# A change to a kernel

A Trainium2 kernel in raw Bass. Each change is traced through the code before it is run; then its result is given, and at the end why.

## The inputs

From the reference program:

~~~python
kernel_name = 'mk_adaln_d1_jaxref_r8_b1b5b4'
~~~

The reference program's inputs, by name, type and shape:

~~~text
L0_attn_x: float32 [4, 1024, 128]
L0_attn_ln_gamma: float32 [128]
L0_attn_ln_beta: float32 [128]
L0_attn_W_in: float32 [512, 128]
L0_attn_conv_w: float32 [256, 1, 4]
L0_attn_conv_b: float32 [256]
L0_attn_W_out: float32 [128, 256]
L0_attn_A: float32 [16, 16]
L0_attn_Bm: float32 [16, 256]
L0_attn_Cm: float32 [16, 256]
L0_ffn_router_w1: float32 [128, 128]
L0_ffn_router_w2: float32 [128, 16]
L0_ffn_w1: float32 [16, 128, 256]
L0_ffn_w2: float32 [16, 128, 256]
L0_ffn_w3: float32 [16, 256, 128]
L0_c: float32 [4, 128]
L0_wmod: float32 [128, 768]
~~~

## The kernel

This version passes the check below. Parts that the changes do not touch are left out, as marked.

~~~python
from contextlib import ExitStack
import concourse.bass as bass
from concourse import mybir
# ... lines 4 to 9 stand in the diff
STEPS = 8
LN_EPS = 1e-5
CAPACITY = 32
CONV_TAPS = 4
LOWEST = -3.4028234e38
class Order:
    def __init__(self, eng, sem):
        self.eng, self.sem, self.at = eng, sem, 0
    def after(self, ins):
        self.at += 1
        ins.then_inc(self.sem, 1)
        self.eng.wait_ge(self.sem, self.at)
def adaln_block(nc, x, vectors, w_mod, w_in_t, w_in_x, w_out_t, a_pair, c_m, b_m_t, router_w1,
                router_w2, w1, w2, w3, out):
    B, L, D = x.shape
    CH = L // STEPS
    INNER = w_in_t.shape[1] // 2
    M = INNER // P
    S = a_pair.shape[0]
    E, _, DFF = w1.shape
    FH = DFF // P
    G = 4
    NG = E // G
    HALF = STEPS // 2
    W = HALF * CH
    UNITS = 2 * B
    SLOTS = 8
    PAD = (STEPS - 1) * S
# ... lines 38 to 43 left out
    with ExitStack() as ctx:
        def sb(name, shape, dt=F32):
            return ctx.enter_context(nc.sbuf_tensor(name, shape, dt))
        def sem(name):
            return ctx.enter_context(nc.semaphore(name))
        bank = [ctx.enter_context(nc.psum_tensor(f"bank{i}", [P, W], F32)) for i in range(8)]
        ident = sb("ident", [P, P])
        ones = sb("ones", [P, P])
        minus_half = sb("minus_half", [P, STEPS])
        batch_row = sb("batch_row", [P, NG, B])
        select_last = sb("select_last", [S, P])
# ... lines 55 to 60 left out
        win_x = sb("win_x", [P, M, D])
        wout_t = sb("wout_t", [P, M, D])
        apair = sb("apair", [S, 2, S])
# ... lines 64 to 70 stand in the diff
        scale_a = sb("scale_a", [P, B, D])
        gates = sb("gates", [P, B, 2 * D])
        mod_b = sb("mod_b", [P, 2, B])
        wout_g = sb("wout_g", [P, B, M, D])
        powers = sb("powers", [S, 3, (STEPS + 1) * S])
        plain = sb("plain", [S, 3, 4, S])
        bin_w = sb("bin_w", [S, D])
        into_pad = sb("into_pad", [P, PAD + P])
        last_pad = sb("last_pad", [P, 2, PAD + P])
# ... lines 80 to 85 left out
        xs = sb("xs", [P, B, STEPS, D])
        hs = sb("hs", [P, B, STEPS, D])
        xhat = sb("xhat", [P, STEPS, D])
        xn = sb("xn", [P, STEPS, D])
        xn_t = sb("xn_t", [P, 2, STEPS, CH])
        u = sb("u", [P, M, STEPS, CH + 1])
        conv = sb("conv", [P, M, B, STEPS * CH])
# ... lines 93 to 100 left out
        xhat3 = sb("xhat3", [P, 2, HALF, D])
        h2_t = sb("h2_t", [P, 2, W])
        routed = xs
# ... lines 104 to 120 stand in the diff
        den = sb("den", [P, 1])
        rden = sb("rden", [P, 1])
        w_top = sb("w_top", [P, CAPACITY])
        slot_at = sb("slot_at", [P, 2, NG * B])
        slot_row = sb("slot_row", [P, NG * B], U32)
# ... lines 126 to 136 left out
        onehot, _ = over(conv, 0, BF16, NG, B, STEPS * CH)
# ... lines 138 to 143 left out
        parts, at = over(gate_z, at, BF16, NG, 3, B, D)
        in_x = [sem(f"in_x{b}") for b in range(B)]
        in_vec, in_wmod, in_win, in_winx, in_wout, in_a, in_bm = (
            sem(n) for n in ("in_vec", "in_wmod", "in_win", "in_winx", "in_wout", "in_a", "in_bm"))
        in_c, in_r1, in_r2 = sem("in_c"), sem("in_r1"), sem("in_r2")
        in_expert = [sem(f"in_expert{i}") for i in range(SLOTS)]
        const_ready = sem("const_ready")
        pool_order, dve_order, act_order = sem("pool_order"), sem("dve_order"), sem("act_order")
# ... lines 152 to 155 left out
        mod_ready = sem("mod_ready")
        gates_ready = sem("gates_ready")
        wout_ready = sem("wout_ready")
        pow_mm, pow_ready = sem("pow_mm"), sem("pow_ready")
        var_ready, rstd_ready = sem("var_ready"), sem("rstd_ready")
        xhat_ready, h_ready, xn_ready = sem("xhat_ready"), sem("h_ready"), sem("xn_ready")
        base_ready = sem("base_ready")
        tr_done, xnt_ready = sem("tr_done"), sem("xnt_ready")
        xz_mm, u_ready, xz_read = sem("xz_mm"), sem("u_ready"), sem("xz_read")
        scan_in = sem("scan_in")
        conv_done, silu_done = sem("conv_done"), sem("silu_done")
# ... lines 167 to 169 left out
        out_mm, x1_ready = sem("out_mm"), sem("x1_ready")
        xhat3_ready, stored = sem("xhat3_ready"), [sem("stored0"), sem("stored1")]
# ... lines 172 to 177 stand in the diff
        picked_in = [sem(f"picked_in{g}") for g in range(NG)]
# ... lines 179 to 181 left out
        hi_ready, mid_ready, lo_ready, rest_ready = (
            sem("hi_ready"), sem("mid_ready"), sem("lo_ready"), sem("rest_ready"))
        onehot_ready = sem("onehot_ready")
        scatter_mm, final_ready = sem("scatter_mm"), sem("final_ready")
        out_stored = sem("out_stored")
        tr_bank = bank[0:2]
# ... lines 188 to 196 stand in the diff
            sp.dma_start(vec[:, :], vectors).then_inc(in_vec, 16)
            sp.dma_start(xs[:, 0], x_rows[0]).then_inc(in_x[0], 16)
            sp.dma_start(wmod[:, :], w_mod).then_inc(in_wmod, 16)
            sp.dma_start(apair[:, :, :], a_pair).then_inc(in_a, 16)
# ... lines 201 to 204 left out
            for b in range(2, B):
                sp.dma_start(xs[:, b], x_rows[b]).then_inc(in_x[b], 16)
            sp.dma_start(wout_t[:, :, :], w_out_t).then_inc(in_wout, 16)
            sp.dma_start(r1[:, :], router_w1).then_inc(in_r1, 16)
# ... lines 209 to 215 stand in the diff
                sp.dma_start(experts[:, s, DFF:2 * DFF], w2[e]).then_inc(in_expert[s], 16)
                sp.dma_start(experts[:, s, 2 * DFF:].rearrange("p (f d) -> p f d", f=FH), w3[e]).then_inc(
# ... lines 218 to 237 left out
        def _(pool):
            order = Order(pool, pool_order)
            order.after(pool.memset(ident[:, :], 0.0))
            pool.affine_select(out=ident[:, :], in_=ident[:, :], compare_op=ALU.not_equal, fill=1.0, base=0,
                               pattern=[[-1, P]], channel_multiplier=1).then_inc(const_ready, 1)
            pool.memset(minus_half[:, :], -0.5).then_inc(const_ready, 1)
            def power(kind, b, j0, n, count):
# ... lines 245 to 285 stand in the diff
            pool.wait_ge(stored[0], 16 * B)
            pool.wait_ge(stored[1], 16 * B)
            for t in range(NG * B):
# ... lines 289 to 292 left out
            for g in range(NG):
                pool.wait_ge(hi_ready, g + 1)
                pool.tensor_tensor(rest, value, parts[:, g, 0], ALU.subtract).then_inc(rest_ready, 1)
                pool.wait_ge(mid_ready, g + 1)
# ... lines 297 to 304 stand in the diff
                act.activation(shift_a[:, b, :], xz_bank[b][:, 0:D], ACT.Copy).then_inc(mod_ready, 1)
            act.wait_ge(mod_mm, B + 1)
# ... lines 307 to 319 stand in the diff
                        act.wait_ge(xz_mm, 8 * (b - 1))
                    act.activation(xn_t[:, b % 2, hf * HALF:(hf + 1) * HALF, :], tr_bank[hf][:, :],
                                   ACT.Identity, scale=gamma, bias=beta).then_inc(xnt_ready, 1)
                n = 8 * b
                for hf in range(2):
# ... lines 325 to 332 stand in the diff
                        act.activation(conv[:, m, b, hf * W:(hf + 1) * W], src[:, :], ACT.Identity,
                                       scale=conv_w[:, CONV_TAPS * m + 3:CONV_TAPS * m + 4],
                                       bias=conv_b[:, m:m + 1]).then_inc(xz_read, 1)
                for hf in range(2):
                    for m in range(M):
                        n += 1
# ... lines 339 to 350 stand in the diff
                act.activation(h2_t[:, hf, :], tr3_bank[:, :], ACT.Identity, scale=mod_b[:, 1, b:b + 1],
                               bias=mod_b[:, 0, b:b + 1]).then_inc(h2_ready, 1)
                act.wait_ge(router_mm, k + 1)
                act.wait_ge(base_ready, B)
# ... lines 355 to 371 stand in the diff
                    act.wait_ge(ffn_mm, G * (g - 1))
# ... lines 373 to 377 left out
            def part(g, i):
                if i == 0:
                    act.wait_ge(value_ready, g + 1)
                    act.activation(parts[:, g, 0], value, ACT.Copy).then_inc(hi_ready, 1)
                elif i == 1:
                    act.wait_ge(rest_ready, 2 * g + 1)
                    act.activation(parts[:, g, 1], rest, ACT.Copy).then_inc(mid_ready, 1)
                else:
                    act.wait_ge(rest_ready, 2 * g + 2)
                    act.activation(parts[:, g, 2], rest, ACT.Copy).then_inc(lo_ready, 1)
            chosen_norm(0)
            for e in range(E):
                g, q = e // G, e % G
                act.wait_ge(ffn_mm, e + 1)
                if e >= 2:
# ... lines 393 to 402 stand in the diff
        def _(pe):
# ... lines 404 to 408 left out
                          stop=True).then_inc(mod_mm, 1)
# ... lines 410 to 439 stand in the diff
                    pe.wait_ge(xn_ready, 2 * b + hf + 1)
# ... lines 441 to 447 left out
                for part in range(2):
                    for hf in range(2):
                        pe.wait_ge(xnt_ready, 2 * b + hf + 1)
                        for m in range(M):
# ... lines 452 to 456 left out
                            pe.matmul(xz_bank[n % 4][:, :], win_t[:, part * INNER + m * P:part * INNER + (m + 1) * P],
                                      xn_t[:, b % 2, hf * HALF:(hf + 1) * HALF, :], start=True, stop=True
                                      ).then_inc(xz_mm, 1)
# ... lines 460 to 470 stand in the diff
                ins = pe.matmul(small_bank[:, 0:B * 16], last_pad[:, 0, PAD - S * i:PAD - S * i + P],
# ... lines 472 to 507 left out
            for n in range(UNITS + 2):
                if n < UNITS:
# ... lines 510 to 514 left out
                    for m in range(M):
                        for k in range(HALF):
                            ins = pe.matmul(sc_bank[m][:, k * CH:(k + 1) * CH],
# ... lines 518 to 531 stand in the diff
                    pe.wait_ge(y_ready, 2 * (k1 + 1))
# ... lines 533 to 535 left out
                    for k in range(HALF):
                        for m in range(M):
                            ins = pe.matmul(out_bank[:, k * D:(k + 1) * D], y[:, k1 % 2, m, k * P:(k + 1) * P],
                                            wout_g[:, b, m, :], start=(m == 0), stop=(m == M - 1))
# ... lines 540 to 565 stand in the diff
                    pe.wait_ge(pickt_ready, g)
                for b in range(B):
                    ins = pe.transpose(ptr_bank[:, b * P:(b + 1) * P], picked[:, g, b, :], ident[:, :])
# ... lines 569 to 583 left out
            for e in range(E):
# ... lines 585 to 594 left out
                                        stop=True)
# ... lines 596 to 617 stand in the diff
            order = Order(dve, dve_order)
            dve.memset(ones[:, :], 1.0).then_inc(ones_ready, 1)
            def ln_stats(kind, src, stats, b, j0, n):
# ... lines 621 to 625 left out
                total, gap, m2, gap2 = (tmp[:, k, 0:n] for k in range(4))
# ... lines 627 to 642 stand in the diff
            def conv_taps(b, m):
                if m == 0:
                    dve.wait_ge(xz_read, 8 * b + 4)
                acc = conv[:, m, b].rearrange("p (j c) -> p j c", c=CH)
                for s in range(1, CONV_TAPS):
                    w = conv_w[:, CONV_TAPS * m + 3 - s:CONV_TAPS * m + 4 - s]
                    dve.scalar_tensor_tensor(out=acc[:, s:, :], in0=u[:, m, 0:STEPS - s, 1:], scalar=w,
                                             in1=acc[:, s:, :], op0=ALU.mult, op1=ALU.add)
                    ins = dve.scalar_tensor_tensor(out=acc[:, 0:s, :], in0=u[:, m, STEPS - s:, 0:CH], scalar=w,
                                                   in1=acc[:, 0:s, :], op0=ALU.mult, op1=ALU.add)
# ... lines 653 to 664 stand in the diff
                if b > 0:
                    dve.wait_ge(gates_ready, b)
                order.after(dve.tensor_scalar(gate_sign, raw, 0.0, 2.0, ALU.is_ge, ALU.mult))
                order.after(dve.scalar_tensor_tensor(out=gate_size, in0=gate_sign, scalar=-1.0, in1=raw,
                                                     op0=ALU.add, op1=ALU.mult))
# ... lines 670 to 719 stand in the diff
                    ins = dve.scalar_tensor_tensor(out=wout_g[:, b, m, :], in0=wout_t[:, m, :], scalar=0.5,
                                                   in1=gates[:, b, 0:D], op0=ALU.mult, op1=ALU.mult)
# ... lines 722 to 742 left out
            dve.tensor_tensor(y1[:, :, :].rearrange("p b C -> p (b C)"), y1[:, :, :].rearrange("p b C -> p (b C)"),
# ... lines 744 to 750 stand in the diff
                    dve.wait_ge(silu_done, 2 * (b + 1))
                    if n >= 2:
                        dve.wait_ge(out_mm, n - 1)
                    for m in range(M):
                        dve.wait_ge(sc_mm, 2 * n + m + 1)
                        dve.tensor_tensor(conv[:, m, b, cols], conv[:, m, b, cols], sc_bank[m][:, :],
                                          ALU.add).then_inc(sc_read, 1)
                        dve.wait_ge(sc_read, 2 * n + m + 1)
# ... lines 759 to 773 stand in the diff
                    dve.wait_ge(out_mm, k1 + 1)
                    dve.wait_ge(base_ready, b + 1)
                    rows = hs[:, b, hf * HALF:(hf + 1) * HALF, :].rearrange("p j d -> p (j d)")
# ... lines 777 to 811 stand in the diff
            def one_hot(t):
                dve.tensor_scalar(onehot[:, t // B, t % B, :], token_of[:, :, :].rearrange("p j c -> p (j c)"),
                                  slot_at[:, 0, t:t + 1], None, ALU.is_equal).then_inc(onehot_ready, 1)
            def expert_value(g):
# ... lines 816 to 818 left out
                for b in range(B):
                    ins = dve.scalar_tensor_tensor(out=value[:, b, :], in0=eout_bank[:, b * D:(b + 1) * D],
# ... lines 821 to 871 left out
~~~

## The check

Each version is built for the chip and then run in the instruction-level simulator with its race detector on. The run must end, and the outputs must be finite and agree with the reference within bounds. A version can fail by a data race, a semaphore race, a deadlock, NaN or inf, wrong values, a read of memory that it has not written, or a refusal by the build. The simulator fills memory that was never written with NaN and refuses most reads of bytes that still belong to an earlier tile.

## Change 1, to the kernel above

~~~diff
--- before.py
+++ after.py
@@ -4,6 +4,7 @@
 F32 = mybir.dt.float32
 BF16 = mybir.dt.bfloat16
 U32 = mybir.dt.uint32
+I32 = mybir.dt.int32
 ALU = mybir.AluOpType
 ACT = mybir.ActivationFunctionType
 P = 128
@@ -64,7 +65,10 @@
         bm_t = sb("bm_t", [P, M, S])
         c_block = sb("c_block", [P, STEPS, INNER])
         r1 = sb("r1", [P, P])
-        r2 = sb("r2", [P, 32])
+        r2 = sb("r2", [P, 2, 2 * E])
+        next_half = sb("next_half", [P, P])
+        lane = sb("lane", [P, 1], I32)
+        half_start = sb("half_start", [P, 1])
         experts = sb("experts", [P, SLOTS, 2 * DFF + FH * D])
         cond_s = sb("cond_s", [P, B])
         shift_a = sb("shift_a", [P, B, D])
@@ -104,17 +108,24 @@
         st1 = sb("st1", [P, STEPS, 6])
         st2 = sb("st2", [P, STEPS, 6])
         tmp = sb("tmp", [P, 4, STEPS])
-        mean = sb("mean", [P, 3, B, STEPS])
+        neg_mean = sb("neg_mean", [P, 3, B, STEPS])
+        neg_shift = sb("neg_shift", [P, 3, B, STEPS])
         var = sb("var", [P, 3, B, STEPS])
         rstd = sb("rstd", [P, 3, B, STEPS])
-        logits = sb("logits", [P, CH, STEPS])
-        left = xn[:, :, :].rearrange("p j d -> p (j d)")
-        exps = xhat[:, :, :].rearrange("p j d -> p (j d)")
-        top = sb("top", [P, CAPACITY])
-        top_at = sb("top_at", [P, CAPACITY], U32)
-        top_at_f = sb("top_at_f", [P, CAPACITY])
-        neg_max = sb("neg_max", [P, 1])
-        exp_all = sb("exp_all", [P, 1])
+        CH2 = CH // 2
+        logits = sb("logits", [P, CH2, STEPS])
+        left = xn[:, 0:HALF, :].rearrange("p j d -> p (j d)")
+        exps = xhat[:, 0:HALF, :].rearrange("p j d -> p (j d)")
+        found = sb("found", [P, 2 * CAPACITY])
+        found_at = sb("found_at", [P, CAPACITY], U32)
+        neg_max = sb("neg_max", [P, 2])
+        half_max = sb("half_max", [P, 2])
+        half_sum = sb("half_sum", [P, 2])
+        half_part = sb("half_part", [P, 2])
+        best = sb("best", [P, CAPACITY])
+        best_token = sb("best_token", [P, CAPACITY])
+        keep = sb("keep", [P, CAPACITY])
+        exp_all = sb("exp_all", [P, 2])
         exp_top = sb("exp_top", [P, 1])
         e_top = sb("e_top", [P, CAPACITY])
         rz = sb("rz", [P, 1])
@@ -172,6 +183,7 @@
         tr3_done, h2_ready, router_mm, routed_ready = (
             sem("tr3_done"), sem("h2_ready"), sem("router_mm"), sem("routed_ready"))
         logits_mm, logits_ready = sem("logits_mm"), sem("logits_ready")
+        found_ready, other_mm, merged = sem("found_ready"), sem("other_mm"), sem("merged")
         max_ready, exp_ready, top_ready, weights_ready = (
             sem("max_ready"), sem("exp_ready"), sem("top_ready"), sem("weights_ready"))
         slots_mm, slots_ready = sem("slots_mm"), sem("slots_ready")
@@ -188,9 +200,12 @@
         xz_bank = bank[2:6]
         y_bank, small_bank = bank[6], bank[7]
         sc_bank, out_bank, tr3_bank, router_bank = bank[2:4], bank[4], bank[0], bank[1]
-        logit_bank = bank[5:7]
+        logit_bank, other_bank = bank[5], bank[6]
         ptr_bank, slot_bank, ffn_bank, eout_bank = bank[0], (bank[1], bank[7]), bank[2:4], bank[4]
         scatter_bank = [bank[5], bank[6], bank[7]]
+        VAR1 = [1, 2] + [2 * b for b in range(2, B)]
+        VAR2 = [min(2 * b + 3, B + b + 1) for b in range(B)]
+        POW = (0, 5, 8)
         block = ctx.enter_context(nc.Block())
         @block.sync
         def _(sp):
@@ -209,7 +224,8 @@
             sp.wait_ge(const_ready, 4)
             for j in range(STEPS):
                 sp.dma_start(c_block[S * j:S * (j + 1), j, :], c_m).then_inc(in_c, 16)
-            sp.dma_start(r2[:, 0:E], router_w2).then_inc(in_r2, 16)
+            sp.dma_start(r2[:, 0, 0:E], router_w2).then_inc(in_r2, 16)
+            sp.dma_start(r2[:, 1, E:2 * E], router_w2).then_inc(in_r2, 16)
             def load_expert(e):
                 s = e % SLOTS
                 sp.dma_start(experts[:, s, 0:DFF], w1[e]).then_inc(in_expert[s], 16)
@@ -245,41 +261,61 @@
                 pool.wait_ge(var_ready, count)
                 pool.tensor_tensor(rstd[:, kind, b, j0:j0 + n], var[:, kind, b, j0:j0 + n],
                                    minus_half[:, 0:n], ALU.pow).then_inc(rstd_ready, 1)
-            pool.memset(r2[:, :], 0.0).then_inc(const_ready, 1)
+            def power(kind, b, j0, n, count):
+                pool.wait_ge(var_ready, count)
+                r = rstd[:, kind, b, j0:j0 + n]
+                ins = pool.tensor_tensor(r, var[:, kind, b, j0:j0 + n], minus_half[:, 0:n], ALU.pow)
+                if kind != 1:
+                    order.after(ins)
+                    ins = pool.tensor_tensor(neg_shift[:, kind, b, j0:j0 + n], neg_mean[:, kind, b, j0:j0 + n], r,
+                                             ALU.mult)
+                ins.then_inc(rstd_ready, 1)
+            pool.memset(r2[:, :, :], 0.0).then_inc(const_ready, 1)
             pool.memset(c_block[:, :, :], 0.0).then_inc(const_ready, 1)
+            pool.wait_ge(const_ready, 2)
+            power(0, 0, 0, STEPS, 1)
             pool.memset(into_pad[:, 0:PAD], 0.0).then_inc(const_ready, 1)
             pool.memset(last_pad[:, :, 0:PAD], 0.0).then_inc(const_ready, 1)
             order.after(pool.memset(select_last[:, :], 0.0))
             pool.affine_select(out=select_last[:, :], in_=select_last[:, :], compare_op=ALU.not_equal,
                                fill=1.0, base=PAD, pattern=[[-1, P]], channel_multiplier=1
                                ).then_inc(const_ready, 1)
-            power(0, 0, 0, STEPS, 1)
+            power(0, 1, 0, STEPS, 2)
             pool.memset(u[:, :, :, 0:1], 0.0).then_inc(const_ready, 1)
             pool.memset(carry2[:, :, 0:1], 0.0).then_inc(const_ready, 1)
             pool.memset(carry1[:, :, 0:1], 0.0).then_inc(const_ready, 1)
             def per_row(table, b):
                 return table[:, b, 0:D].unsqueeze(1).to_broadcast([P, STEPS, D])
+            def modulated(b):
+                pool.wait_ge(xhat_ready, b + 1)
+                pool.wait_ge(mod_ready, b + 1)
+                order.after(pool.tensor_tensor(hs[:, b], xhat[:, :, :], per_row(scale_a, b), ALU.mult))
+                pool.tensor_tensor(hs[:, b], hs[:, b], per_row(shift_a, b), ALU.add).then_inc(h_ready, 1)
             def base(b):
                 pool.wait_ge(xn_ready, 2 * (b + 1))
                 pool.wait_ge(gates_ready, B)
                 order.after(pool.tensor_tensor(hs[:, b], hs[:, b], per_row(gates, b), ALU.mult))
                 pool.tensor_tensor(hs[:, b], hs[:, b], xs[:, b], ALU.add).then_inc(base_ready, 1)
+            modulated(0)
             for b in range(B):
-                pool.wait_ge(xhat_ready, b + 1)
-                pool.wait_ge(mod_ready, b + 1)
-                order.after(pool.tensor_tensor(hs[:, b], xhat[:, :, :], per_row(scale_a, b), ALU.mult))
-                pool.tensor_tensor(hs[:, b], hs[:, b], per_row(shift_a, b), ALU.add).then_inc(h_ready, 1)
+                power(1, b, 0, STEPS, VAR2[b])
                 if b + 1 < B:
-                    power(0, b + 1, 0, STEPS, 2 * b + 2)
-                power(1, b, 0, STEPS, 2 * b + 3 if b + 1 < B else 2 * B)
+                    modulated(b + 1)
                 if b > 0:
                     base(b - 1)
+                if b + 2 < B:
+                    power(0, b + 2, 0, STEPS, VAR1[b + 2])
             base(B - 1)
             pool.wait_ge(xz_mm, 8 * B)
             pool.iota(token_of[:, :, :], pattern=[[1, STEPS], [STEPS, CH]], base=0, channel_multiplier=0,
                       allow_small_or_imprecise_dtypes=True).then_inc(const_ready, 1)
             pool.iota(batch_row[:, :, :], pattern=[[0, NG], [L, B]], base=0, channel_multiplier=0,
                       allow_small_or_imprecise_dtypes=True).then_inc(const_ready, 1)
+            pool.iota(lane[:, :], pattern=[[0, 1]], base=0, channel_multiplier=1).then_inc(const_ready, 1)
+            order.after(pool.memset(next_half[:, :], 0.0))
+            pool.affine_select(out=next_half[:, :], in_=next_half[:, :], compare_op=ALU.not_equal,
+                               fill=1.0, base=-E, pattern=[[-1, P]], channel_multiplier=1
+                               ).then_inc(const_ready, 1)
             for n in range(UNITS):
                 power(2, n // 2, (n % 2) * HALF, HALF, 2 * B + n + 1)
             pool.wait_ge(slots_ready, 1)
@@ -297,8 +333,33 @@
                 pool.tensor_tensor(rest, rest, parts[:, g, 1], ALU.subtract).then_inc(rest_ready, 1)
         @block.scalar
         def _(act):
+            def norm(kind, dst, src, b, j0, n, ready):
+                act.wait_ge(rstd_ready, ready)
+                for j in range(n):
+                    ins = act.activation(dst(j), src(j), ACT.Identity, scale=rstd[:, kind, b, j0 + j:j0 + j + 1],
+                                         bias=neg_shift[:, kind, b, j0 + j:j0 + j + 1])
+                return ins
+            def first_norm(b):
+                if b > 0:
+                    act.wait_ge(h_ready, b)
+                norm(0, lambda j: xhat[:, j, :], lambda j: xs[:, b, j, :], b, 0, STEPS, VAR1[b]
+                     ).then_inc(xhat_ready, 1)
+            def silu_conv(b, m):
+                act.wait_ge(conv_done, 2 * b + m + 1)
+                act.activation(conv[:, m, b], conv[:, m, b], ACT.Silu).then_inc(silu_done, 1)
+            def power_steps(r):
+                for k, n in enumerate((1, 2, 4)):
+                    act.wait_ge(pow_mm, POW[r] + k + 1)
+                    ins = act.activation(powers[:, r, (n + 1) * S:(2 * n + 1) * S], small_bank[0:S, 0:n * S], ACT.Copy)
+                    if n == 4 and r < 2:
+                        act.activation(powers[:, r + 1, S:2 * S], small_bank[0:S, 3 * S:4 * S], ACT.Copy)
+                        ins = act.activation(plain[:, r + 1, 0, :], small_bank[0:S, 4 * S:5 * S], ACT.Copy)
+                    elif n < 4:
+                        ins = act.activation(plain[:, r, k + 1, :], small_bank[0:S, n * S:(n + 1) * S], ACT.Copy)
+                    ins.then_inc(pow_ready, 1)
             act.wait_ge(in_vec, 16)
             act.activation(cond_s[:, :], cond, ACT.Silu).then_inc(cond_ready, 1)
+            first_norm(0)
             for b in range(B):
                 act.wait_ge(mod_mm, b + 1)
                 act.activation(scale_a[:, b, :], xz_bank[b][:, D:2 * D], ACT.Identity, bias=1.0)
@@ -307,13 +368,20 @@
             act.activation(mod_b[:, 0, :], small_bank[:, 0:B], ACT.Copy)
             act.activation(mod_b[:, 1, :], small_bank[:, B:2 * B], ACT.Identity, bias=1.0
                            ).then_inc(mod_ready, 1)
-            def silu_conv(b):
-                for m in range(M):
-                    act.wait_ge(conv_done, 2 * b + m + 1)
-                    act.activation(conv[:, m, b], conv[:, m, b], ACT.Silu).then_inc(silu_done, 1)
+            act.wait_ge(const_ready, 1)
+            act.wait_ge(in_a, 16)
+            for r in range(3):
+                act.activation(powers[:, r, 0:S], ident[0:S, 0:S], ACT.Copy)
+            act.activation(powers[:, 0, S:2 * S], apair[:, 1, :], ACT.Copy)
+            act.activation(plain[:, 0, 0, :], apair[:, 0, :], ACT.Copy).then_inc(pow_ready, 1)
+            power_steps(0)
+            act.wait_ge(pow_mm, 4)
+            act.activation(bin_w[:, :], small_bank[0:S, 0:D], ACT.Copy).then_inc(pow_ready, 1)
+            act.wait_ge(pow_mm, 5)
+            act.activation(into_pad[:, PAD:], small_bank[:, 0:P], ACT.Copy).then_inc(pow_ready, 1)
             for b in range(B):
-                if b > 0:
-                    silu_conv(b - 1)
+                if b + 1 < B:
+                    first_norm(b + 1)
                 for hf in range(2):
                     act.wait_ge(tr_done, 2 * b + hf + 1)
                     if b > 1:
@@ -325,8 +393,10 @@
                     for m in range(M):
                         n += 1
                         act.wait_ge(xz_mm, n)
-                        if n == 1:
+                        if b == 0:
                             act.wait_ge(const_ready, 8)
+                        else:
+                            act.wait_ge(conv_done, 2 * b)
                         src = xz_bank[(n - 1) % 4]
                         act.activation(u[:, m, hf * HALF:(hf + 1) * HALF, 1:],
                                        src[:, :].rearrange("p (j c) -> p j c", c=CH), ACT.Copy)
@@ -339,12 +409,27 @@
                         act.wait_ge(xz_mm, n)
                         act.activation(gate_z[:, m, b, hf * W:(hf + 1) * W], xz_bank[(n - 1) % 4][:, :],
                                        ACT.Tanh, scale=0.5).then_inc(xz_read, 1)
+                if b in (1, 2):
+                    power_steps(b)
+                    if b == 2:
+                        act.wait_ge(pow_mm, 12)
+                        act.activation(last_pad[:, 0, PAD:], small_bank[:, 0:P], ACT.Copy)
+                        act.activation(last_pad[:, 1, PAD:], small_bank[:, P:2 * P], ACT.Copy).then_inc(pow_ready, 1)
+                if b > 0:
+                    for m in range(M):
+                        silu_conv(b - 1, m)
             act.wait_ge(scan_in, B)
             act.activation(y1[:, :, :], y_bank[:, :], ACT.Copy).then_inc(scan_step, 1)
-            silu_conv(B - 1)
+            for m in range(M):
+                silu_conv(B - 1, m)
             for n in range(2, UNITS + 2):
                 k = n - 2
                 b, hf = k // 2, k % 2
+                if k >= 2:
+                    act.wait_ge(tr3_done, k - 1)
+                    act.wait_ge(stored[hf], 16 * (k // 2))
+                norm(2, lambda j: xhat3[:, hf, j, :], lambda j: hs[:, b, hf * HALF + j, :], b, hf * HALF, HALF,
+                     2 * B + k + 1).then_inc(xhat3_ready, 1)
                 act.wait_ge(tr3_done, k + 1)
                 if k >= 2:
                     act.wait_ge(router_mm, k - 1)
@@ -355,17 +440,12 @@
                 act.activation(routed[:, b, hf * HALF:(hf + 1) * HALF, :],
                                router_bank[:, :].rearrange("p (j c) -> p j c", c=CH), ACT.Silu
                                ).then_inc(routed_ready, 1)
-            act.wait_ge(logits_mm, 1)
-            act.activation(logits[:, :, 0:HALF].rearrange("p c j -> p j c"),
-                           logit_bank[0][:, :].rearrange("p (j c) -> p j c", c=CH), ACT.Copy
-                           ).then_inc(logits_ready, 1)
             act.wait_ge(max_ready, 1)
-            act.wait_ge(logits_ready, 2)
             act.activation(exps, logits[:, :, :].rearrange("p c j -> p (c j)"), ACT.Exp, bias=neg_max[:, 0:1],
-                           accum_out=exp_all[:, 0:1]).then_inc(exp_ready, 1)
-            act.wait_ge(top_ready, 1)
-            act.activation(e_top[:, :], top[:, :], ACT.Exp, bias=neg_max[:, 0:1],
-                           accum_out=exp_top[:, 0:1]).then_inc(exp_ready, 1)
+                           accum_out=half_sum[:, 0:1]).then_inc(exp_ready, 1)
+            act.wait_ge(max_ready, 2)
+            act.activation(e_top[:, :], best[:, :], ACT.Exp, bias=neg_max[:, 1:2], accum_out=exp_top[:, 0:1])
+            act.activation(half_part[:, :], half_max[:, :], ACT.Exp, bias=neg_max[:, 1:2]).then_inc(exp_ready, 1)
             def chosen_norm(g):
                 act.wait_ge(ptr_done, g + 1)
                 if g >= 2:
@@ -393,10 +473,13 @@
                     act.wait_ge(hidden_ready, e - 1)
                 act.activation(silu_g[:, e % 2, :], ffn_bank[e % 2][:, 0:FH * P], ACT.Silu
                                ).then_inc(silu_g_ready, 1)
-                if g >= 1 and q >= 1:
-                    part(g - 1, q - 1)
-                if q == G - 1 and g + 1 < NG:
+                if g >= 1 and q >= 2:
+                    part(g - 1, q - 2)
+                if g >= 2 and q == 0:
+                    part(g - 2, 2)
+                if q == 1 and g + 1 < NG:
                     chosen_norm(g + 1)
+            part(NG - 2, 2)
             for i in range(3):
                 part(NG - 1, i)
         @block.tensor
@@ -410,30 +493,24 @@
             pe.matmul(small_bank[:, 0:B], wmod[:, 3 * D:4 * D], cond_s[:, :], start=True, stop=True)
             pe.matmul(small_bank[:, B:2 * B], wmod[:, 4 * D:5 * D], cond_s[:, :], start=True, stop=True
                       ).then_inc(mod_mm, 1)
-            step = 0
-            for r in range(3):
+            def power_products(r):
                 tb = powers[:, r, :]
                 for k, n in enumerate((1, 2, 4)):
-                    step += 1
-                    pe.wait_ge(pow_ready, step)
-                    pe.matmul(y_bank[0:S, 0:n * S], plain[:, r, k, :], tb[:, S:(n + 1) * S], start=True,
+                    pe.wait_ge(pow_ready, (1, 6, 9)[r] + k)
+                    pe.matmul(small_bank[0:S, 0:n * S], plain[:, r, k, :], tb[:, S:(n + 1) * S], start=True,
                               stop=True)
-                    pe.matmul(y_bank[0:S, n * S:(n + 1) * S], tb[:, n * S:(n + 1) * S], plain[:, r, k, :],
+                    pe.matmul(small_bank[0:S, n * S:(n + 1) * S], tb[:, n * S:(n + 1) * S], plain[:, r, k, :],
                               start=True, stop=True).then_inc(pow_mm, 1)
+            power_products(0)
             pe.wait_ge(in_bm, 16)
             pe.wait_ge(in_winx, 16)
-            pe.wait_ge(pow_ready, 10)
+            pe.wait_ge(pow_ready, 4)
             for m in range(M):
-                ins = pe.matmul(y_bank[0:S, 0:D], bm_t[:, m, :], win_x[:, m, :], start=(m == 0),
+                ins = pe.matmul(small_bank[0:S, 0:D], bm_t[:, m, :], win_x[:, m, :], start=(m == 0),
                                 stop=(m == M - 1))
             ins.then_inc(pow_mm, 1)
-            pe.wait_ge(pow_ready, 11)
-            pe.matmul(y_bank[:, 0:P], bin_w[:, :], powers[:, 0, 0:P], start=True, stop=True)
-            pe.wait_ge(const_ready, 7)
-            for r in (1, 2):
-                ins = pe.matmul(y_bank[:, r * P:(r + 1) * P], select_last[:, :], powers[:, r, 0:P], start=True,
-                                stop=True)
-            ins.then_inc(pow_mm, 1)
+            pe.wait_ge(pow_ready, 5)
+            pe.matmul(small_bank[:, 0:P], bin_w[:, :], powers[:, 0, 0:P], start=True, stop=True).then_inc(pow_mm, 1)
             pe.wait_ge(in_win, 16)
             for b in range(B):
                 for hf in range(2):
@@ -460,11 +537,23 @@
                             n += 1
                     if part == 0:
                         if b == 0:
-                            pe.wait_ge(pow_ready, 12)
+                            pe.wait_ge(pow_ready, 6)
+                            pe.wait_ge(const_ready, 5)
                         for i in range(STEPS):
                             ins = pe.matmul(y_bank[:, b * CH:(b + 1) * CH], into_pad[:, PAD - S * i:PAD - S * i + P],
                                             xn_t[:, b % 2, i, :], start=(i == 0), stop=(i == STEPS - 1))
                         ins.then_inc(scan_in, 1)
+                if b in (1, 2):
+                    power_products(b)
+                    if b == 2:
+                        pe.wait_ge(pow_ready, 12)
+                        pe.wait_ge(const_ready, 7)
+                        for r in (1, 2):
+                            ins = pe.matmul(small_bank[:, (r - 1) * P:r * P], select_last[:, :],
+                                            powers[:, r, 0:P], start=True, stop=True)
+                        ins.then_inc(pow_mm, 1)
+            pe.wait_ge(pow_ready, 13)
+            pe.wait_ge(const_ready, 6)
             pe.wait_ge(scan_step, 1)
             y1v = y1[:, :, :].rearrange("p b (C i) -> p b C i", i=STEPS)
             for i in range(STEPS):
@@ -518,14 +607,6 @@
                                             c_block[:, hf * HALF + k, m * P:(m + 1) * P], y1[:, b, :],
                                             start=True, stop=True)
                         ins.then_inc(sc_mm, 1)
-                if n >= 2:
-                    k2 = n - 2
-                    pe.wait_ge(xhat3_ready, k2 + 1)
-                    if k2 >= 1:
-                        pe.wait_ge(h2_ready, k2)
-                    for k in range(HALF):
-                        ins = pe.transpose(tr3_bank[:, k * P:(k + 1) * P], xhat3[:, k2 % 2, k, :], ident[:, :])
-                    ins.then_inc(tr3_done, 1)
                 if 1 <= n <= UNITS:
                     k1 = n - 1
                     b = k1 // 2
@@ -540,26 +621,43 @@
                     ins.then_inc(out_mm, 1)
                 if n >= 2:
                     k2 = n - 2
+                    pe.wait_ge(xhat3_ready, k2 + 1)
+                    if k2 >= 1:
+                        pe.wait_ge(h2_ready, k2)
+                    for k in range(HALF):
+                        ins = pe.transpose(tr3_bank[:, k * P:(k + 1) * P], xhat3[:, k2 % 2, k, :], ident[:, :])
+                    ins.then_inc(tr3_done, 1)
+                if n >= 2:
+                    k2 = n - 2
                     pe.wait_ge(h2_ready, k2 + 1)
                     pe.wait_ge(in_r1, 16)
                     if k2 >= 1:
                         pe.wait_ge(routed_ready, k2)
                     pe.matmul(router_bank[:, :], r1[:, :], h2_t[:, k2 % 2, :], start=True, stop=True
                               ).then_inc(router_mm, 1)
-            pe.wait_ge(in_r2, 16)
+            pe.wait_ge(in_r2, 32)
             pe.wait_ge(routed_ready, UNITS)
-            for hf in range(2):
+            for h in range(2):
                 for b in range(B):
-                    ins = pe.matmul(logit_bank[hf][32 * b:32 * b + 32, :], r2[:, :],
-                                    routed[:, b, hf * HALF:(hf + 1) * HALF, :], start=True, stop=True)
-                ins.then_inc(logits_mm, 1)
+                    ins = pe.matmul(logit_bank[32 * b:32 * b + 32, :], r2[:, h, :],
+                                    routed[:, b, :, h * (CH // 2):(h + 1) * (CH // 2)], start=(h == 0), stop=(h == 1))
+            ins.then_inc(logits_mm, 1)
+            pe.wait_ge(const_ready, 14)
+            pe.wait_ge(found_ready, 1)
+            pe.matmul(other_bank[:, 0:2 * CAPACITY], next_half[:, :], found[:, :], start=True, stop=True
+                      ).then_inc(other_mm, 1)
             pick = ident[:, :].rearrange("p (b r q) -> p q r b", b=B, q=G)
-            for what, (src, ready) in enumerate(((top_at_f, 1), (w_top, 2))):
-                pe.wait_ge(weights_ready, ready)
+            for what, src in enumerate((best_token, w_top)):
+                pe.wait_ge(weights_ready, what + 1)
                 for q in range(G):
                     ins = pe.matmul(slot_bank[what][32 * q:32 * q + 32, 0:NG * B], src[:, :],
                                     pick[:, q, 0:NG, :], start=True, stop=True)
                 ins.then_inc(slots_mm, 1)
+                if what == 0:
+                    pe.wait_ge(exp_ready, 1)
+                    pe.wait_ge(merged, 1)
+                    pe.matmul(other_bank[:, 2 * CAPACITY:2 * CAPACITY + 1], next_half[:, :], half_sum[:, 0:1],
+                              start=True, stop=True).then_inc(other_mm, 1)
             def pick_transposes(g):
                 pe.wait_ge(picked_in[g], 16 * B)
                 if g >= 1:
@@ -596,22 +694,32 @@
                 ins.then_inc(ffn_mm, 1)
                 if q == 0 and g >= 1:
                     expert_out(g - 1)
-                if q == 2 and g + 1 < NG:
+                if q == 1 and g + 1 < NG:
                     pick_transposes(g + 1)
             expert_out(NG - 1)
-            pe.wait_ge(onehot_ready, NG * B)
-            pe.wait_ge(lo_ready, NG)
-            for n in range(UNITS):
+            def scatter(n, g):
                 b, hf = n // 2, n % 2
-                if n >= 3:
-                    pe.wait_ge(final_ready, n - 2)
                 for k in range(HALF):
                     j = hf * HALF + k
-                    for g in range(NG):
-                        for part in range(3):
-                            ins = pe.matmul(scatter_bank[n % 3][:, k * D:(k + 1) * D],
-                                            onehot[:, g, b, j * CH:(j + 1) * CH], parts[:, g, part, b, :],
-                                            start=(g == 0 and part == 0), stop=(g == NG - 1 and part == 2))
+                    for i in range(3):
+                        ins = pe.matmul(scatter_bank[n % 3][:, k * D:(k + 1) * D],
+                                        onehot[:, g, b, j * CH:(j + 1) * CH], parts[:, g, i, b, :],
+                                        start=(g == 0 and k == 0 and i == 0),
+                                        stop=(g == NG - 1 and k == HALF - 1 and i == 2))
+                return ins
+            AHEAD = 3
+            pe.wait_ge(onehot_ready, NG * B)
+            pe.wait_ge(lo_ready, NG - 1)
+            for n in range(AHEAD):
+                for g in range(NG - 1):
+                    scatter(n, g)
+            pe.wait_ge(lo_ready, NG)
+            for n in range(AHEAD):
+                scatter(n, NG - 1).then_inc(scatter_mm, 1)
+            for n in range(AHEAD, UNITS):
+                pe.wait_ge(final_ready, n - 2)
+                for g in range(NG):
+                    ins = scatter(n, g)
                 ins.then_inc(scatter_mm, 1)
         @block.vector
         def _(dve):
@@ -627,16 +735,20 @@
                 dve.tensor_tensor(gap, mu_e, mu_o, ALU.subtract)
                 dve.tensor_tensor(total, mu_e, mu_o, ALU.add)
                 order.after(dve.tensor_tensor(m2, m2_e, m2_o, ALU.add))
-                dve.tensor_scalar(mean[:, kind, b, j0:j0 + n], total, 0.5, None, ALU.mult)
+                dve.tensor_scalar(neg_mean[:, kind, b, j0:j0 + n], total, -0.5, None, ALU.mult)
                 dve.tensor_scalar(m2, m2, 1.0 / D, LN_EPS, ALU.mult, ALU.add)
                 order.after(dve.tensor_tensor(gap2, gap, gap, ALU.mult))
                 dve.scalar_tensor_tensor(out=var[:, kind, b, j0:j0 + n], in0=gap2, scalar=0.25, in1=m2,
                                          op0=ALU.mult, op1=ALU.add).then_inc(var_ready, 1)
-            def normalise(kind, dst, src, b, j0, n):
-                for j in range(n):
-                    ins = dve.tensor_scalar(dst(j), src(j), mean[:, kind, b, j0 + j:j0 + j + 1],
-                                            rstd[:, kind, b, j0 + j:j0 + j + 1], ALU.subtract, ALU.mult)
-                return ins
+            def second_norm(b):
+                dve.wait_ge(rstd_ready, VAR2[b])
+                if b > 0:
+                    dve.wait_ge(tr_done, 2 * b)
+                for j in range(STEPS):
+                    ins = dve.tensor_scalar(xn[:, j, :], hs[:, b, j, :], neg_mean[:, 1, b, j:j + 1],
+                                            rstd[:, 1, b, j:j + 1], ALU.add, ALU.mult)
+                    if j % HALF == HALF - 1:
+                        ins.then_inc(xn_ready, 1)
             def stats_a(b):
                 dve.wait_ge(in_x[b], 16)
                 ln_stats(0, lambda j: xs[:, b, j, :], st1, b, 0, STEPS)
@@ -653,12 +765,13 @@
                     if s < CONV_TAPS - 1:
                         order.after(ins)
                 ins.then_inc(conv_done, 1)
-            stats_a(0)
             dve.wait_ge(ones_ready, 1)
             dve.wait_ge(cond_ready, 1)
             for b in range(B):
                 dve.tensor_scalar(cond_rows[:, b, :], ones[:, :], cond_s[:, b:b + 1], None, ALU.mult
                                   ).then_inc(cond_rows_ready, 1)
+            stats_a(0)
+            stats_a(1)
             for b in range(B):
                 dve.wait_ge(mod_ready, b + 1)
                 raw = xz_bank[b][:, 2 * D:4 * D]
@@ -670,50 +783,15 @@
                 order.after(dve.tensor_scalar(gate_size, gate_size, 0.25, None, ALU.max))
                 dve.scalar_tensor_tensor(out=gates[:, b, :], in0=gate_sign, scalar=-1.0,
                                          in1=gate_size, op0=ALU.add, op1=ALU.mult).then_inc(gates_ready, 1)
-            dve.wait_ge(const_ready, 1)
-            dve.wait_ge(in_a, 16)
-            for r in range(3):
-                dve.tensor_copy(powers[:, r, 0:S], ident[0:S, 0:S])
-            dve.tensor_copy(powers[:, 0, S:2 * S], apair[:, 1, :])
-            dve.tensor_copy(plain[:, 0, 0, :], apair[:, 0, :]).then_inc(pow_ready, 1)
-            step = 0
-            for r in range(3):
-                for k, n in enumerate((1, 2, 4)):
-                    step += 1
-                    dve.wait_ge(pow_mm, step)
-                    ins = dve.tensor_copy(powers[:, r, (n + 1) * S:(2 * n + 1) * S], y_bank[0:S, 0:n * S])
-                    if n == 4 and r < 2:
-                        dve.tensor_copy(powers[:, r + 1, S:2 * S], y_bank[0:S, 3 * S:4 * S])
-                        ins = dve.tensor_copy(plain[:, r + 1, 0, :], y_bank[0:S, 4 * S:5 * S])
-                    elif n < 4:
-                        ins = dve.tensor_copy(plain[:, r, k + 1, :], y_bank[0:S, n * S:(n + 1) * S])
-                    ins.then_inc(pow_ready, 1)
-            dve.wait_ge(pow_mm, 10)
-            dve.tensor_copy(bin_w[:, :], y_bank[0:S, 0:D]).then_inc(pow_ready, 1)
-            dve.wait_ge(pow_mm, 11)
-            dve.wait_ge(const_ready, 6)
-            dve.tensor_copy(into_pad[:, PAD:], y_bank[:, 0:P])
-            dve.tensor_copy(last_pad[:, 0, PAD:], y_bank[:, P:2 * P])
-            dve.tensor_copy(last_pad[:, 1, PAD:], y_bank[:, 2 * P:3 * P]).then_inc(pow_ready, 1)
             for b in range(B):
-                if b > 0:
-                    dve.wait_ge(h_ready, b)
-                dve.wait_ge(rstd_ready, 1 if b == 0 else 2 * b)
-                normalise(0, lambda j: xhat[:, j, :], lambda j: xs[:, b, j, :], b, 0, STEPS
-                          ).then_inc(xhat_ready, 1)
-                if b + 1 < B:
-                    stats_a(b + 1)
-                if b > 0:
-                    conv_taps(b - 1, 0)
                 dve.wait_ge(h_ready, b + 1)
                 ln_stats(1, lambda j: hs[:, b, j, :], st2, b, 0, STEPS)
                 if b > 0:
+                    conv_taps(b - 1, 0)
                     conv_taps(b - 1, 1)
-                    dve.wait_ge(tr_done, 2 * b)
-                dve.wait_ge(rstd_ready, 2 * b + 3 if b + 1 < B else 2 * B)
-                for hf in range(2):
-                    normalise(1, lambda j: xn[:, hf * HALF + j, :], lambda j: hs[:, b, hf * HALF + j, :], b,
-                              hf * HALF, HALF).then_inc(xn_ready, 1)
+                second_norm(b)
+                if b + 2 < B:
+                    stats_a(b + 2)
             dve.wait_ge(in_wout, 16)
             for b in range(B):
                 for m in range(M):
@@ -744,7 +822,10 @@
                               tr_bank[1][:, :], ALU.add).then_inc(state_ready, 1)
             conv_taps(B - 1, 0)
             conv_taps(B - 1, 1)
-            for n in range(UNITS + 2):
+            dve.wait_ge(const_ready, 13)
+            order.after(dve.tensor_scalar(lane[:, :], lane[:, :], E, None, ALU.bitwise_and))
+            order.after(dve.tensor_scalar(half_start[:, :], lane[:, :], float(L // 2 // E), None, ALU.mult))
+            for n in range(UNITS + 1):
                 if n < UNITS:
                     b, hf = n // 2, n % 2
                     cols = slice(hf * W, (hf + 1) * W)
@@ -759,15 +840,6 @@
                         dve.scalar_tensor_tensor(out=y[:, n % 2, m, :], in0=gate_z[:, m, b, cols], scalar=1.0,
                                                  in1=conv[:, m, b, cols], op0=ALU.add, op1=ALU.mult
                                                  ).then_inc(y_ready, 1)
-                if n >= 2:
-                    k2 = n - 2
-                    b, hf = k2 // 2, k2 % 2
-                    dve.wait_ge(rstd_ready, 2 * B + k2 + 1)
-                    if k2 >= 2:
-                        dve.wait_ge(tr3_done, k2 - 1)
-                        dve.wait_ge(stored[hf], 16 * (k2 // 2))
-                    normalise(2, lambda j: xhat3[:, hf, j, :], lambda j: hs[:, b, hf * HALF + j, :], b,
-                              hf * HALF, HALF).then_inc(xhat3_ready, 1)
                 if 1 <= n <= UNITS:
                     k1 = n - 1
                     b, hf = k1 // 2, k1 % 2
@@ -777,35 +849,51 @@
                     dve.tensor_tensor(rows, rows, out_bank[:, :], ALU.add).then_inc(x1_ready, 1)
                     dve.wait_ge(x1_ready, k1 + 1)
                     ln_stats(2, lambda j: hs[:, b, hf * HALF + j, :], st1, b, hf * HALF, HALF)
-            dve.wait_ge(logits_mm, 2)
-            dve.tensor_copy(logits[:, :, HALF:].rearrange("p c j -> p j c"),
-                            logit_bank[1][:, :].rearrange("p (j c) -> p j c", c=CH)).then_inc(logits_ready, 1)
-            dve.wait_ge(logits_ready, 2)
+            dve.wait_ge(logits_mm, 1)
+            order.after(dve.tensor_copy(logits[:, :, :].rearrange("p c j -> p j c"),
+                                        logit_bank[:, :].rearrange("p (j c) -> p j c", c=CH // 2)))
             flat = logits[:, :, :].rearrange("p c j -> p (c j)")
             for r in range(CAPACITY // 8):
                 src = flat if r == 0 else left
-                eight = top[:, 8 * r:8 * r + 8]
+                eight = found[:, 8 * r:8 * r + 8]
                 order.after(dve.max(eight, src))
                 if r == 0:
-                    dve.tensor_scalar(neg_max[:, :], top[:, 0:1], -1.0, None, ALU.mult).then_inc(max_ready, 1)
-                ins = dve.max_index(top_at[:, 8 * r:8 * r + 8], eight, src)
+                    dve.tensor_scalar(neg_max[:, 0:1], found[:, 0:1], -1.0, None, ALU.mult).then_inc(max_ready, 1)
+                ins = dve.max_index(found_at[:, 8 * r:8 * r + 8], eight, src)
                 if r + 1 < CAPACITY // 8:
-                    order.after(dve.match_replace(left, eight, src, LOWEST))
-                else:
-                    ins.then_inc(top_ready, 1)
-            dve.wait_ge(top_ready, 1)
-            dve.tensor_copy(top_at_f[:, :], top_at[:, :]).then_inc(weights_ready, 1)
+                    ins = dve.match_replace(left, eight, src, LOWEST)
+                order.after(ins)
+            dve.tensor_scalar(found[:, CAPACITY:], found_at[:, :], half_start[:, 0:1], None, ALU.add
+                              ).then_inc(found_ready, 1)
+            dve.wait_ge(other_mm, 1)
+            other = other_bank[:, CAPACITY - 1::-1]
+            other_token = other_bank[:, 2 * CAPACITY - 1:CAPACITY - 1:-1]
+            dve.tensor_tensor(keep[:, :], found[:, 0:CAPACITY], other, ALU.is_ge)
+            dve.tensor_tensor(best[:, :], found[:, 0:CAPACITY], other, ALU.max)
+            order.after(dve.tensor_tensor(best_token[:, :], found[:, CAPACITY:], other_token, ALU.subtract))
+            order.after(dve.tensor_tensor(best_token[:, :], best_token[:, :], keep[:, :], ALU.mult))
+            dve.tensor_tensor(best_token[:, :], best_token[:, :], other_token, ALU.add).then_inc(weights_ready, 1)
+            dve.tensor_copy(half_max[:, 0:1], found[:, 0:1])
+            order.after(dve.tensor_copy(half_max[:, 1:2], other_bank[:, 0:1]))
+            merged_at = dve.tensor_tensor(neg_max[:, 1:2], half_max[:, 0:1], half_max[:, 1:2], ALU.max)
+            merged_at.then_inc(merged, 1)
+            dve.wait_ge(slots_mm, 1)
+            dve.wait_ge(const_ready, 12)
+            dve.tensor_tensor(slot_row[:, :], slot_bank[0][:, 0:NG * B], batch_row[:, :, :].rearrange("p g b -> p (g b)"),
+                              ALU.add).then_inc(slots_ready, 1)
+            dve.tensor_copy(slot_at[:, 0, :], slot_bank[0][:, 0:NG * B])
+            dve.wait_ge(merged, 1)
+            dve.tensor_scalar(neg_max[:, 1:2], neg_max[:, 1:2], -1.0, None, ALU.mult).then_inc(max_ready, 1)
+            dve.wait_ge(other_mm, 2)
+            order.after(dve.tensor_copy(half_sum[:, 1:2], other_bank[:, 2 * CAPACITY:2 * CAPACITY + 1]))
             dve.wait_ge(exp_ready, 2)
-            order.after(dve.reciprocal(rz[:, :], exp_all[:, :]))
+            order.after(dve.tensor_tensor(exp_all[:, :], half_part[:, :], half_sum[:, :], ALU.mult))
+            order.after(dve.tensor_tensor(exp_all[:, 0:1], exp_all[:, 0:1], exp_all[:, 1:2], ALU.add))
+            order.after(dve.reciprocal(rz[:, :], exp_all[:, 0:1]))
             order.after(dve.tensor_scalar(den[:, :], exp_top[:, :], rz[:, 0:1], 1e-9, ALU.mult, ALU.add))
             order.after(dve.reciprocal(rden[:, :], den[:, :]))
             dve.tensor_scalar(w_top[:, :], e_top[:, :], rz[:, 0:1], rden[:, 0:1], ALU.mult, ALU.mult
                               ).then_inc(weights_ready, 1)
-            dve.wait_ge(slots_mm, 1)
-            dve.wait_ge(const_ready, 12)
-            dve.tensor_copy(slot_at[:, 0, :], slot_bank[0][:, 0:NG * B])
-            dve.tensor_tensor(slot_row[:, :], slot_bank[0][:, 0:NG * B], batch_row[:, :, :].rearrange("p g b -> p (g b)"),
-                              ALU.add).then_inc(slots_ready, 1)
             dve.wait_ge(slots_mm, 2)
             dve.tensor_copy(slot_at[:, 1, :], slot_bank[1][:, 0:NG * B]).then_inc(slots_ready, 1)
             dve.wait_ge(slots_ready, 2)
~~~

### Trace

1. Hunks in order.
 - I32 is added. `r2` becomes [P,2,2E]. New `next_half`, `lane`, `half_start`.
 - `mean` becomes `neg_mean`, with `neg_shift` new. `logits` is halved. New `found`, `best`, `keep`, `half_*`. New semaphores `found_ready`, `other_mm`, `merged`. `logit_bank`=bank 5, `other_bank`=bank 6. Tables VAR1, VAR2, POW.
 - SP: two DMAs into `r2`.
 - Pool: new `power`, `modulated`, reordered loop, `lane` and `next_half` built.
 - ACT: LN 0 and LN 2 applies, power copies, silu after tanh, the merge exps, `part` and `chosen_norm` moved.
 - PE: power products in `small_bank`, spread over b; transposes moved after the out matmul; half-split logits, merge matmuls, pick at q==1, scatter ahead.
 - DVE: reordered statistics, `second_norm`, the top-32 merge.

2. Sizes. A bank has W=512 columns, so CH=128 and L=1024. `xz_bank[b][:, 2D:4D]` gives D=128. r2 fills a 32-row quadrant, so 2E=32 and E=16. B=4, NG=4, S=16. `logits` shrinks by 2048 bytes, while `next_half` adds 512, `neg_shift` 384, `r2` 128 and the rest a few hundred. Space is no issue.

3. var_ready. DVE: stats_a(0)=1, stats_a(1)=2, LN1(0)=3, stats_a(2)=4, LN1(1)=5, stats_a(3)=6, LN1(2)=7, LN1(3)=8. VAR1=[1,2,4,6] and VAR2=[3,5,7,8] match. Pool raises rstd_ready in the same sequence: power(0,0), (0,1), (1,0), (0,2), (1,1), (0,3), (1,2), (1,3). The third kind starts at 9 on both sides. Is `neg_mean` finished when Pool reads it? It precedes an `order.after` on gap2, which precedes the var increment.

4. Pool reads `minus_half` in power(0,0) after `pool.wait_ge(const_ready, 2)`. Increments 1 and 2 are ident and minus_half, both from Pool. The Trainium skill's GPSIMD engine reference has each core take instructions in order, with completion joined over all eight, so a count of 2 covers minus_half. Power kinds 0 and 2 put `order.after(ins)` between the pow and the multiply.

5. Power counts. PE raises pow_mm 1,2,3 (r=0), 4 bin, 5 into, 6-8, 9-11, 12. ACT waits POW[r]+k+1, which is 1-3, 6-8, 9-11, then 12. ACT raises pow_ready 1, 2-4, 5, 6, 7-9, 10-12, 13. PE waits 1,2,3; 4; 5; 6; 6,7,8; 9,10,11; 12; 13. Each PE write to `small_bank` follows ACT's last read of it. The first follows pow_ready 1, which ACT issues after the two `mod_b` reads. Closed.

6. Removed waits: pow_ready used to come from DVE after the gates, so it also protected `xz_bank[0..3]` while DVE read `raw`. Can PE now overwrite them? The first xz matmul waits `xnt_ready` 1, which follows tr_done 1, then xn_ready 1, from `second_norm(0)` on DVE behind all four gates computations. That chain closes it. DVE's const_ready 6 wait goes too; PE now waits 5 before into_pad, 7 before select_last and 6 before last_pad.

7. Deadlock check in the main loop. At b=1 ACT's first_norm(2) needs h_ready 2 and rstd_ready 4. Pool's modulated(1) needs xhat_ready 2, from ACT's b=0. Power(0,2) needs var_ready 4, which DVE raises after second_norm(0), itself needing rstd 3. At b=2 first_norm(3) needs h_ready 3 and rstd 6; Pool's base(0) before it needs xn_ready 2 and gates_ready 4; var 6 follows second_norm(1), which needs xz_read 4 (ACT b=0) and tr_done 2. No cycle.

8. ACT writes `u` and, for b>0, waits conv_done 2b, replacing the moved silu. DVE runs both conv_taps(b-1) before second_norm(b), so the count arrives. For b=0 const_ready 8 covers column 0 of u. silu_done stays in order b=0..3, two each.
 `xhat` rewrite waits h_ready b. Whether an overlay in the omitted lines shares `xhat` with the gate temporaries is not printed.

9. Out loop. DVE n=2 waits out_mm 2; PE n=2 issues out(1) before the transposes of k2=0, and needs y_ready 4, given by DVE n=1. The transposes wait xhat3_ready 1, from ACT after rstd 9. ACT waits tr3_done k-1 and stored before rewriting a half. DVE runs n=0..8, so out(7) is consumed.

10. Logits. r2[:,0] fills columns 0:16 and r2[:,1] fills 16:32, both loaded after const_ready 4; PE waits 32, the full count of both DMAs. For each quadrant h=0 starts and h=1 adds. The skill's PSUM page confines a start to the bank and quadrants written, so batches do not clear each other. The moving operand is 8×64=512. Rows 16..31 hold tokens 512..1023. `lane & 16` times 512/16=32 gives 512. Is the immediate legal? The lane is int32 and E is an int; the skill takes a raw 32-bit immediate in bit mode; how the builder encodes the int is not shown.

11. const_ready: batch_row 12, lane 13, next_half 14. DVE waits 13, PE 14; Pool reaches them after xz_mm 32, which does not depend on DVE's later work. `next_half` has 1 where p = i+16, so row i gets found of row i+16. Rows 112..127 get 0 and others get finite neighbours, which `pick` multiplies by zero.

12. Merge. Two descending lists of 32: max(A[i], B[31-i]) is exactly the top 32. `other_bank[:, 31::-1]` covers 31..0, and 63:31:-1 covers 63..32. Tokens follow `keep`, so e_top and the token share a slot. Each VectorE operation has at most one PSUM input. The sum is exp(m0-m)·s0 + exp(m1-m)·s1, right.
 PE rewrites column 64 of other_bank only after `merged` 1, behind all DVE reads. DVE waits slots_mm 1 before negating; PE needs only weights 1 for that. No cycle. exp_ready 2 covers e_top and half_part, in ACT order.

13. `slots_ready` 1 is raised by slot_row, the table Pool needs; slot_at[:,0] is covered by the wait for 2, raised later on DVE.

14. Experts. ACT part order: (0,0) e=6, (0,1) e=7, (0,2) e=8, (1,0) e=10, (1,1) e=11, (1,2) e=12, (2,0), (2,1), then (2,2) after the loop. Is `rest` overwritten early? Pool waits hi_ready g+1, which ACT issues after lo(g-1). chosen_norm(2) at e=5 waits ffn_mm 4; PE's pick at q==1 follows ffn_mm of the same e. Consistent.

15. Scatter. One start per bank, at g=0, k=0, i=0, clears the bits; the columns of k=1..3 overwrite first and add later. The three banks 5, 6, 7 differ while interleaved. lo_ready 3 covers parts 0..2; lo_ready 4 precedes the last. n=3 waits final_ready 1, the read of bank 5.

16. Every counter and buffer that is printed closes. The riskiest new access is PE's second write to `other_bank` beside DVE's reads, closed by `pe.wait_ge(merged, 1)`. What remains are unseen overlays and how the builder takes the reversed slices and the integer immediate. The forecast is a pass.

Verdict before the run: it passes the check (chance of passing: 77 in 100).

### Result

The version passed the check.

## Why change 1 passed

A near version failed with a data race:

~~~text
RaceCondition: Single-core race (core 0)
READ(minus_half) without proper synchronization with prior op WRITE(minus_half) which is Pool instruction #8, but this READ is only synchronized with Pool instructions through #5.
Prior Instruction I-165 :  PL Memset out=[dt.float32@minus_half_set:[[8, 128], [1, 8]]] mode=Const constant=3204448256  update:S[const_ready]++1
Current Instruction I-169 :  PL TensorTensor wait:S[var_ready]>=1 out=[dt.float32@rstd_set:[[96, 128], [1, 8]]] in=[dt.float32@var_set:[[96, 128], [1, 8]], dt.float32@minus_half_set:[[8, 128], [1, 8]]] op=AluOpType.pow  update:S[pool_order]++1
~~~

From that version to this one:

~~~diff
--- before.py
+++ after.py
@@ -273,4 +273,5 @@
             pool.memset(r2[:, :, :], 0.0).then_inc(const_ready, 1)
             pool.memset(c_block[:, :, :], 0.0).then_inc(const_ready, 1)
+            pool.wait_ge(const_ready, 2)
             power(0, 0, 0, STEPS, 1)
             pool.memset(into_pad[:, 0:PAD], 0.0).then_inc(const_ready, 1)
~~~

The change moves the first power call to just after the `r2` and `c_block` memsets. It reads `minus_half`, written shortly before by `pool.memset(minus_half[:, :], -0.5).then_inc(const_ready, 1)`. In the old kernel the call stood after `order.after(pool.memset(select_last[:, :], 0.0))`, and that later wait on Pool's own semaphore also covered the memset. The move takes the call ahead of this wait.

The new line `pool.wait_ge(const_ready, 2)` replaces it. Increment 1 is the ident `affine_select`, increment 2 the `minus_half` memset, and both come from Pool.

The near version differs only by lacking that line. Its message names the pair: memset I-165, Pool instruction #8, and the pow I-169, "only synchronized with Pool instructions through #5". I-169's own `var_ready` wait does not cover the memset.

The rule comes from the message: program order on Pool does not order a read after an earlier Pool write. The Trainium skill's GPSIMD reference likewise says consecutive Pool instructions are no barrier between the cores and that the wait belongs on the producer's semaphore.

The other moved work is also kept in order by printed waits, among them pow_ready 1 to 13, `merged`, and conv_done 2b.

The trace in hindsight. The forecast was right. Step 4 decided it: it took the read of `minus_half` and named the wait and its two increments. Step 16 named the second write to `other_bank` as the riskiest new access. That write touches column 64, while the DVE reads cover columns 0 to 63 of the same bank and `merged` orders them; the near run shows `minus_half` was the place one line away from failing. The pass settles, for the build and the simulator, the integer immediate of step 10, the reversed PSUM slices and the overlays in left-out lines that steps 8 and 16 left open. It settles nothing about them on a chip.

To carry over. When a Pool instruction is moved earlier, list the Pool self-waits it now precedes, and check that each constant it reads from an earlier Pool write is still covered, by a wait on that write's increment or on a later Pool compute instruction's, or by an explicit drain.
